# A change to a kernel

A Trainium2 kernel in Tile for eight cores. Each change is traced through the code before it is run; then its result is given, and at the end why.

## The inputs

From the reference program:

~~~python
kernel_name = 'mk_metaformer_d1_conv_nhwc512_7bcb44'
~~~

The reference program's inputs, by name, type and shape, before any split over the cores:

~~~text
x: bfloat16 [64, 14, 14, 512]
L0_conv_Wu: bfloat16 [512, 1024]
L0_conv_bu: bfloat16 [1024]
L0_conv_Wv: bfloat16 [512, 1024]
L0_conv_bv: bfloat16 [1024]
L0_conv_Wo: bfloat16 [1024, 512]
L0_conv_bo: bfloat16 [512]
L0_conv_rpe_pos_w: bfloat16 [2, 512]
L0_conv_rpe_pos_b: bfloat16 [512]
L0_conv_rpe_w1: bfloat16 [512, 512]
L0_conv_rpe_b1: bfloat16 [512]
L0_conv_rpe_w2: bfloat16 [512, 512]
L0_conv_rpe_b2: bfloat16 [512]
L0_conv_rpe_w3: bfloat16 [512, 512]
L0_conv_rpe_b3: bfloat16 [512]
L0_conv_rpe_out_w: bfloat16 [512, 1024]
L0_conv_rpe_out_b: bfloat16 [1024]
L0_ffn_fc1_w: bfloat16 [2048, 512]
L0_ffn_fc1_b: bfloat16 [2048]
L0_ffn_fc2_w: bfloat16 [256, 2048]
L0_ffn_fc2_b: bfloat16 [256]
~~~

## The kernel

This version passes the check below.

~~~python
from contextlib import ExitStack
import numpy as np
import ml_dtypes
import concourse.tile as tile
from concourse import bass, mybir
from concourse.kernels.custom_comms.mesh import (
    tile_mesh_allgather_device,
    tile_mesh_alltoall_device,
)
from concourse.libnrt import (
    PhysicalAddress,
    get_dma_mask_from_physical,
    logical_to_physical_core_id,
)
BF = mybir.dt.bfloat16
F32 = mybir.dt.float32
AF = mybir.ActivationFunctionType
OP = mybir.AluOpType
GROUPS = [list(range(8))]
ALL = ("core_a", "core_b", "hbm")
NPOS = 92
TOK = 1568
NPS = [128, 128, 128, 128, 112, 80, 80]
OFF = [0, 128, 256, 384, 512, 624, 704]
NT = len(NPS)
NS = 5
def rank_on_chip(arm, r):
    return logical_to_physical_core_id(
        arm.logical - arm.logical % 8 + r, arm.node_id_4, trn_type="TRN2"
    )
def input_shard_spec():
    return {
        "x": (ALL, None, None, None),
        "L0_ffn_fc1_w": (ALL, None),
        "L0_ffn_fc2_w": (None, ALL),
    }
def _consts():
    ident = np.eye(128, dtype=np.float32)
    sel = np.zeros((128, 128), np.float32)
    sel[:64, :64] = np.eye(64)
    sel[64:, 64:] = np.eye(64)
    half = 0.5 * ident
    neg = -0.5 * ident
    n, m = 256, 512
    pos = np.linspace(0.0, 1.0, m, dtype=np.float32) * np.float32(n - 1)
    i0 = np.clip(np.floor(pos).astype(np.int32), 0, n - 2)
    w = pos - i0.astype(np.float32)
    interp = np.zeros((m, n), np.float32)
    interp[np.arange(m), i0] += 1.0 - w
    interp[np.arange(m), i0 + 1] += w
    interp = interp.reshape(4, 128, 256).transpose(1, 0, 2).reshape(128, 1024)
    mats = np.concatenate([ident, sel, half, neg, interp], axis=1)
    q = np.minimum(np.arange(8 * NPOS), 27 * 27 - 1)
    yy, xx = 13 - q // 27, 13 - q % 27
    post = np.stack([yy, xx, np.ones_like(yy)]).astype(np.float32)
    gam = (0.999 ** (np.abs(yy) + np.abs(xx))).astype(np.float32)
    return (
        mats.astype(ml_dtypes.bfloat16),
        post.astype(ml_dtypes.bfloat16),
        gam.reshape(8 * NPOS, 1),
    )
def kernel(tc: tile.TileContext, ins: dict, outs: list) -> None:
    nc = tc.nc
    out = outs[0]
    ins = {k: v[tuple(slice(None) for _ in v.shape)] for k, v in ins.items()}
    out = out[:, :, :, :]
    mats, post, gam = _consts()
    mats_d = nc.inline_tensor(mats, name="c_mats")
    post_d = nc.inline_tensor(post, name="c_post")
    gam_d = nc.inline_tensor(gam, name="c_gam")
    A_d = nc.dram_tensor("a_all", (8 * NPOS, 128), BF)
    W_d = nc.dram_tensor("w_all", (8, 128, 1024), BF)
    with (
        tc.tile_pool(name="cst", bufs=1) as cst,
        tc.tile_pool(name="reg", bufs=1) as reg,
        tc.tile_pool(name="wk", bufs=2) as wk,
        ExitStack() as psum,
        tc.manual_schedule(engines={mybir.EngineType.PE}),
    ):
        pp = psum.enter_context(tc.tile_pool(name="ps", bufs=3, space=bass.MemoryType.PSUM))
        pp1 = psum.enter_context(tc.tile_pool(name="ps1", bufs=2, space=bass.MemoryType.PSUM))
        def bank(name):
            return pp1.tile([128, 512], F32, name=name, tag="bank")
        def bank16(name):
            return pp1.tile([128, 1024], BF, name=name, tag="bank")
        def bank2(name):
            return pp.tile([128, 2, 512], F32, name=name, tag="bank2")
        XNT, WU, WV, U, T, VS, VA = np.cumsum(
            [0, 12544, 8192, 8192, 25088, 75264, 32768]
        ).tolist()
        def at(shape, dt, off, name):
            return reg.tile(shape, dt, name=name, offset=int(off))
        mm = nc.tensor.matmul
        mhalf = cst.tile([128, 2], F32, name="mhalf")
        nc.gpsimd.memset(mhalf[:], -0.5)
        halfs = cst.tile([1, 128], BF, name="halfs")
        nc.vector.memset(halfs[:], 0.5)
        idle = cst.tile([128, 512], BF, name="idle")
        nc.vector.memset(idle[:], 0.0)
        def keep_busy(n):
            pw_ = bank2("idle_ps")[:, 0]
            for _ in range(n):
                mm(pw_, lhsT=idle[:, 0:128], rhs=idle[:], start=True, stop=True)
        pid = nc.sync.partition_id()
        mat = cst.tile([128, 1536], BF, name="mat")
        ident, sel = mat[:, 0:128], mat[:, 128:256]
        halfI, negI = mat[:, 256:384], mat[:, 384:512]
        interp = mat[:, 512:1536].rearrange("p (k c) -> p k c", k=4)
        x_sb = at([128, NT, 2, 512], BF, VA, "x_sb")
        xv = ins["x"].flatten().rearrange("(p e c) -> p e c", e=2, c=512)
        def load_x(queue, dst, t, n=1):
            src = xv[OFF[t] : OFF[t] + n * NPS[t]].rearrange("(t p) e c -> p t e c", t=n)
            queue.dma_start(out=dst[0 : NPS[t]], in_=src)
        posT = cst.tile([3, NPOS], BF, name="posT")
        gamt = cst.tile([NPOS, 1], F32, name="gamt")
        pw = at([3, 512], BF, T + 56320, "pw")
        wv = at([128, 4, 1024], BF, WV, "wv")
        wu = at([128, 4, 1024], BF, WU, "wu")
        wvv = ins["L0_conv_Wv"].rearrange("(k p) f -> p k f", p=128)
        junk0 = cst.tile([1, 2], BF, name="junk0")
        load_x(nc.sync, x_sb[:, 0:1], 0)
        load_x(nc.scalar, x_sb[:, 1:2], 1)
        nc.scalar.dma_start(out=mat[:, 0:512], in_=mats_d[:, 0:512])
        nc.scalar.dma_start(out=wv[:, 0:2], in_=wvv[:, 0:2])
        nc.scalar.dma_start(out=wv[:, 2:4], in_=wvv[:, 2:4])
        nc.scalar.activation(junk0[:], mhalf[0:1, :], AF.Silu)
        nc.sync.dma_start(out=posT[:], in_=post_d[:, bass.ds(pid * NPOS, NPOS)])
        nc.sync.dma_start(out=pw[0:2, :], in_=ins["L0_conv_rpe_pos_w"])
        nc.sync.dma_start(
            out=pw[2:3, :], in_=ins["L0_conv_rpe_pos_b"].rearrange("(o f) -> o f", o=1)
        )
        rw, rb = [], []
        for i in (1, 2, 3):
            rw.append(at([128, 4, 512], BF, T + 28672 + 4096 * (i - 1), f"rw{i}"))
            rb.append(at([NPOS, 512], BF, T + 57344 + 1024 * (i - 1), f"rb{i}"))
        row = at([128, 4, 1024], BF, T + 40960, "row")
        rob = at([NPOS, 1024], BF, T + 60416, "rob")
        def load_rw(i):
            nc.sync.dma_start(
                out=rw[i - 1][:],
                in_=ins[f"L0_conv_rpe_w{i}"].rearrange("(k p) f -> p k f", p=128),
            )
        def load_rb(i):
            nc.sync.dma_start(
                out=rb[i - 1][:], in_=ins[f"L0_conv_rpe_b{i}"].partition_broadcast(NPOS)
            )
        bvt = cst.tile([98, 1024], BF, name="bvt")
        load_rw(1)
        load_x(nc.sync, x_sb[:, 2:4], 2, 2)
        nc.sync.dma_start(out=bvt[:], in_=ins["L0_conv_bv"].partition_broadcast(98))
        load_rb(1)
        load_rw(2)
        load_rb(2)
        load_rw(3)
        load_rb(3)
        load_x(nc.sync, x_sb[:, 4:5], 4)
        load_x(nc.sync, x_sb[:, 5:7], 5, 2)
        nc.sync.dma_start(
            out=row[:],
            in_=ins["L0_conv_rpe_out_w"].rearrange("(k p) f -> p k f", p=128),
        )
        nc.sync.dma_start(out=rob[:], in_=ins["L0_conv_rpe_out_b"].partition_broadcast(NPOS))
        nc.sync.dma_start(out=gamt[:], in_=gam_d[bass.ds(pid * NPOS, NPOS), :])
        f1 = at([128, 2, 512], BF, VA + 28672, "f1")
        nc.sync.dma_start(
            out=f1[:], in_=ins["L0_ffn_fc1_w"].rearrange("(b p) c -> p b c", p=128)
        )
        f2 = at([128, 2, 256], BF, VA + 30720, "f2")
        nc.sync.dma_start(
            out=f2[:], in_=ins["L0_ffn_fc2_w"].rearrange("(b p) h -> p b h", p=128)
        )
        nc.sync.dma_start(out=mat[:, 512:1536], in_=mats_d[:, 512:1536])
        nc.sync.dma_start(
            out=wu[:], in_=ins["L0_conv_Wu"].rearrange("(k p) f -> p k f", p=128)
        )
        brow = cst.tile([24, 128], BF, name="brow")
        nc.sync.dma_start(
            out=brow[0:8, :], in_=ins["L0_conv_bu"].rearrange("(m p) -> m p", p=128)
        )
        nc.sync.dma_start(
            out=brow[8:24, :], in_=ins["L0_ffn_fc1_b"].rearrange("(m p) -> m p", p=128)
        )
        b2 = cst.tile([1, 256], BF, name="b2")
        nc.sync.dma_start(
            out=b2[:], in_=ins["L0_ffn_fc2_b"].rearrange("(o f) -> o f", o=1)
        )
        def ln_stats(src, n, eps):
            stat = wk.tile([128, 2, 6], F32, name="stat")[0:n]
            mv = wk.tile([128, 2, 4], F32, name="mv")[0:n]
            for e in range(2):
                nc.vector.bn_stats(stat[:, e, :], src[:, e, :])
            for e in range(2):
                nc.vector.bn_aggr(mv[:, e, 0:2], stat[:, e, :])
            nc.vector.tensor_scalar(mv[:, :, 2], mv[:, :, 1], eps, None, OP.add)
            nc.gpsimd.tensor_tensor(mv[:, :, 2], mv[:, :, 2], mhalf[0:n, :], OP.pow)
            return mv
        def ln_shift(mv):
            nc.vector.scalar_tensor_tensor(
                mv[:, :, 3], mv[:, :, 0], -1.0, mv[:, :, 2], OP.mult, OP.mult
            )
        xn = at([128, NT, 2, 512], BF, VA + 14336, "xn")
        xnT = at([128, 4, TOK], BF, XNT, "xnT")
        mvs = {}
        def norm_stats(t):
            mvs[t] = ln_stats(x_sb[0 : NPS[t], t], NPS[t], 1e-6)
        def norm_tile(t):
            mv = mvs[t]
            ln_shift(mv)
            for e in range(2):
                args = xn[0 : NPS[t], t, e, :], x_sb[0 : NPS[t], t, e, :]
                if t < 2:
                    nc.vector.tensor_scalar(
                        *args, mv[:, e, 2:3], mv[:, e, 3:4], OP.mult, OP.add
                    )
                elif e == 0:
                    nc.scalar.activation(
                        *args, AF.Identity, bias=mv[:, e, 3:4], scale=mv[:, e, 2:3]
                    )
                else:
                    nc.gpsimd.tensor_scalar(
                        *args, mv[:, e, 2:3], mv[:, e, 3:4], OP.mult, OP.add
                    )
        def norm_flip(t):
            tp = bank16("xtp")
            n = NPS[t]
            tpv = tp[:, 0 : 8 * n].rearrange("p (k e n) -> p k e n", k=4, e=2)
            for e in range(2):
                for k in range(4):
                    nc.tensor.transpose(
                        tpv[:, k, e, :], xn[0:n, t, e, k * 128 : (k + 1) * 128], ident[0:n, 0:n]
                    )
            dst = xnT[:, :, 2 * OFF[t] : 2 * (OFF[t] + n)].rearrange("p k (n e) -> p k e n", e=2)
            nc.scalar.copy(dst, tpv)
        a_src = at([NPOS, 8, 128], BF, T + 62464, "a_src")
        def rpe_steps():
            r = bank("r0")
            mm(r[0:NPOS, :], lhsT=posT[:], rhs=pw[:], start=True, stop=True)
            yield
            rs = None
            for i in range(4):
                if rs is None:
                    rr = r[0:NPOS, :]
                else:
                    rrt = at([NPOS, 512], F32, T + 64512 + 2048 * (i % 2), "rr")
                    rr = rrt[:]
                    nc.vector.scalar_tensor_tensor(
                        rr, r[0:NPOS, :], rs[:], rb[i - 1][:], OP.mult, OP.add
                    )
                hh = at([NPOS, 512], BF, T + 68608 + 1024 * (i % 2), "hh")
                nc.vector.tensor_scalar(hh[:], rr, 0.0, None, OP.max)
                junk = at([NPOS, 512], BF, T + 70656, "junk")
                rs = wk.tile([NPOS, 1], F32, name="rs")
                nc.scalar.activation(
                    junk[:], rr, AF.Square, scale=float(512**-0.5), accum_out=rs[:]
                )
                nc.gpsimd.tensor_scalar(rs[:], rs[:], 1e-6, None, OP.add)
                nc.gpsimd.tensor_tensor(rs[:], rs[:], mhalf[0:NPOS, 0:1], OP.pow)
                yield
                tp = bank16("rtp")
                for k in range(4):
                    nc.tensor.transpose(
                        tp[:, k * NPOS : (k + 1) * NPOS],
                        hh[:, k * 128 : (k + 1) * 128],
                        ident[0:NPOS, 0:NPOS],
                    )
                hT = at([128, 4, NPOS], BF, T + 71680 + 736 * (i % 2), "hT")
                nc.vector.tensor_copy(
                    hT[:], tp[:, 0 : 4 * NPOS].rearrange("p (k n) -> p k n", k=4)
                )
                yield
                if i < 3:
                    r = bank("r")
                    for k in range(4):
                        mm(r[0:NPOS, :], lhsT=hT[:, k, :], rhs=rw[i][:, k, :], start=(k == 0), stop=(k == 3))
                    yield
            rsg = wk.tile([NPOS, 1], F32, name="rsg")
            nc.vector.tensor_tensor(rsg[:], rs[:], gamt[:], OP.mult)
            robg = at([NPOS, 1024], BF, T + 53248, "robg")
            nc.scalar.mul(robg[:], rob[:], gamt[:])
            for n in range(2):
                pa = bank("pa")
                for k in range(4):
                    mm(
                        pa[0:NPOS, :],
                        lhsT=hT[:, k, :],
                        rhs=row[:, k, n * 512 : (n + 1) * 512],
                        start=(k == 0),
                        stop=(k == 3),
                    )
                nc.vector.scalar_tensor_tensor(
                    a_src[:, 4 * n : 4 * n + 4, :].rearrange("p s c -> p (s c)"),
                    pa[0:NPOS, :],
                    rsg[:],
                    robg[:, n * 512 : (n + 1) * 512],
                    OP.mult,
                    OP.add,
                )
            tile_mesh_alltoall_device(
                tc, A_d[:, :], a_src[:], "R p S c -> S (R p) c", replica_groups=GROUPS
            )
            for i in range(7):
                src = bass.AP(
                    tensor=A_d[:, :].tensor,
                    offset=i * 27 * 128,
                    ap=[[128, 14], [27 * 128, 21], [1, 14 * 128]],
                )
                nc.sync.dma_start(
                    out=tt[i * 14 : (i + 1) * 14].rearrange("p (s q) c -> p s (q c)", s=21), in_=src
                )
            yield
        wsrc = cst.tile([128, 1024], BF, name="wsrc")
        biasT = cst.tile([128, 24], F32, name="biasT")
        def fold_ffn():
            fT = cst.tile([128, 4, 256], BF, name="fT")
            fp = bank16("fp")
            fpv = fp[:].rearrange("p (k h) -> p k h", k=4)
            for k in range(4):
                for hb in range(2):
                    nc.tensor.transpose(
                        fpv[:, k, hb * 128 : (hb + 1) * 128], f1[:, hb, k * 128 : (k + 1) * 128], ident
                    )
            nc.scalar.copy(fT[:], fpv)
            fq = bank16("fq")
            for hb in range(2):
                for ob in range(2):
                    nc.tensor.transpose(
                        fq[:, hb * 256 + ob * 128 : hb * 256 + ob * 128 + 128],
                        f2[:, ob, hb * 128 : (hb + 1) * 128],
                        ident,
                    )
            nc.scalar.mul(wsrc[:, 512:1024], fq[:, 0:512], 0.5)
            yield
            fo = bank("fo")
            for blk in range(2):
                for k in range(4):
                    mm(
                        fo[:, blk * 256 : (blk + 1) * 256],
                        lhsT=interp[:, k, blk * 128 : (blk + 1) * 128],
                        rhs=fT[:, k, :],
                        start=(k == 0),
                        stop=(k == 3),
                    )
            nc.scalar.copy(wsrc[:, 0:512], fo[:])
            yield
            biasp = bank("biasp")
            mm(biasp[:, 0:24], lhsT=brow[:], rhs=ident[0:24, 0:24], start=True, stop=True)
            nc.vector.tensor_copy(biasT[:], biasp[:, 0:24])
            yield
        v_src = at([98, 8, 2048], BF, VS, "v_src")
        v_all = at([98, 8, 2048], BF, VA, "v_all")
        vsv = v_src[:].rearrange("p s (j c) -> p s j c", j=16)
        pvs = {}
        def v_half(i):
            b, h, n = i // 4, i // 2 % 2, i % 2
            if n == 0:
                pvs[0] = bank2("pv")
            pv = pvs[0]
            for k in range(4):
                mm(
                    pv[0:98, n, :],
                    lhsT=xnT[:, k, b * 196 + h * 98 : b * 196 + h * 98 + 98],
                    rhs=wv[:, k, n * 512 : (n + 1) * 512],
                    start=(k == 0),
                    stop=(k == 3),
                )
            if n == 0:
                return
            vpre = wk.tile([98, 1024], BF, name="vpre")
            nc.vector.tensor_add(
                vpre[:], pv[0:98].rearrange("p n c -> p (n c)"), bvt[:]
            )
            nc.scalar.activation(
                vsv[:, :, b * 2 + h, :], vpre[:].rearrange("p (s c) -> p s c", s=8), AF.Silu
            )
        u = at([128, 8 * TOK], BF, U, "u")
        def u_tiles(t, n=1):
            return u[:, 16 * OFF[t] : 16 * (OFF[t] + n * NPS[t])].rearrange(
                "p (t k c) -> p t k c", t=n, k=8
            )
        def u_block(m):
            for banks in (((0, 2), (2, 2)), ((4, 1), (5, 2))):
                pu = bank2("pu")
                for j, (t, n) in enumerate(banks):
                    lo, w = 2 * OFF[t], 2 * n * NPS[t]
                    for k in range(4):
                        mm(
                            pu[:, j, 0:w],
                            lhsT=wu[:, k, m * 128 : (m + 1) * 128],
                            rhs=xnT[:, k, lo : lo + w],
                            start=(k == 0),
                            stop=(k == 3),
                        )
                if banks[0][1] == 2:
                    nc.scalar.activation(
                        u_tiles(0, 4)[:, :, m, :],
                        pu[:].rearrange("p a (t c) -> p (a t) c", t=2),
                        AF.Silu,
                        bias=biasT[:, m : m + 1],
                    )
                else:
                    for j, (t, n) in enumerate(banks):
                        nc.scalar.activation(
                            u_tiles(t, n)[:, :, m, :],
                            pu[:, j, 0 : 2 * n * NPS[t]].rearrange("p (t c) -> p t c", t=n),
                            AF.Silu,
                            bias=biasT[:, m : m + 1],
                        )
        tt = at([98, 21 * 14, 128], BF, T, "tt")
        rpe = rpe_steps()
        step = lambda: next(rpe, None)
        fold = fold_ffn()
        fstep = lambda: next(fold)
        S, N, F = (
            lambda t: lambda: norm_stats(t),
            lambda t: lambda: norm_tile(t),
            lambda t: lambda: norm_flip(t),
        )
        plan = {
            2: [F(1)],
            3: [step],
            4: [step, step, N(2)],
            6: [F(2), step, S(3)],
            7: [step, step],
            8: [N(3)],
            9: [step, S(4)],
            10: [F(3), step, N(4)],
            11: [step],
            12: [S(5)],
            14: [F(4), N(5)],
            16: [F(5), S(6)],
            18: [N(6)],
            20: [F(6)],
            24: [fstep],
            27: [fstep],
            29: [fstep],
        }
        with tc.manual_schedule(engines={mybir.EngineType.DVE}):
            norm_stats(0)
            keep_busy(12)
            step()
            norm_stats(1)
            norm_tile(0)
            norm_flip(0)
            keep_busy(2)
            step()
            step()
            norm_tile(1)
            keep_busy(2)
            v_half(0)
            keep_busy(2)
            step()
            norm_stats(2)
            step()
            v_half(1)
        for i in range(2, 32):
            for f in plan.get(i, ()):
                f()
            v_half(i)
        while step():
            pass
        tile_mesh_alltoall_device(tc, v_all[:], v_src[:], replica_groups=GROUPS)
        tile_mesh_allgather_device(
            tc, W_d[:, :, :], wsrc[:], "R p f -> S R p f", replica_groups=GROUPS
        )
        for m in range(4):
            u_block(m)
        xr = [at([128, 4, 2, 512], BF, WV, "xr0"), at([128, 3, 2, 512], BF, VS + 25088, "xr1")]
        load_x(nc.sync, xr[1][:, 0:1], 4)
        load_x(nc.sync, xr[1][:, 1:3], 5, 2)
        load_x(nc.sync, xr[0][:], 0, 4)
        bot = cst.tile([128, 512], BF, name="bot")
        nc.sync.dma_start(out=bot[:], in_=ins["L0_conv_bo"].partition_broadcast(128))
        yc = at([128, 196, 64], BF, VS, "yc")
        vav = v_all[:].rearrange("p r (b j) -> p (r b) j", b=8)
        for g in range(16):
            pc = bank2("pc")
            pcv = pc[:, :, 0:392].rearrange("p a (c q) -> p a c q", c=2)
            for cc in range(4):
                c = 4 * g + cc
                for h in range(2):
                    for hi in range(2):
                        mm(
                            pcv[hi * 64 : (hi + 1) * 64, cc // 2, cc % 2, :],
                            lhsT=vav[:, :, h * 128 + c + 64 * hi],
                            rhs=tt[:, 98 * h : 98 * h + 196, c + 64 * hi],
                            start=(h == 0),
                            stop=(h == 1),
                        )
            dst = yc[:, :, 4 * g : 4 * g + 4].rearrange("p q (a c) -> p a c q", a=2)
            if g % 2 == 0:
                nc.vector.tensor_copy(dst, pcv)
            else:
                nc.scalar.copy(dst, pcv)
        wo = at([128, 8, 512], BF, T + 61440, "wo")
        nc.sync.dma_start(
            out=wo[:], in_=ins["L0_conv_Wo"].rearrange("(k p) f -> p k f", p=128)
        )
        wg = at([128, 8, 1024], BF, T + 45056, "wg")
        nc.sync.dma_start(out=wg[:], in_=W_d[:, :, :].rearrange("r p f -> p r f"))
        xb = at([128, NT, 2, 512], BF, T + 26624, "xb")
        for t in range(NT):
            for e in range(2):
                n = NPS[t]
                nc.gpsimd.tensor_add(xb[0:n, t, e, :], xr[t // 4][0:n, t % 4, e, :], bot[0:n])
        yt = at([128, 64, 196], BF, T, "yt")
        for g in range(14):
            py = bank2("py")
            for a in range(2):
                pyv = py[:, a, 0:448].rearrange("p (q b) -> p q b", q=7)
                for q in range(7):
                    for hi in range(2):
                        mm(
                            pyv[hi * 64 : (hi + 1) * 64, q, :],
                            lhsT=yc[:, 195 - g * 14 - a * 7 - q, :],
                            rhs=sel[:, hi * 64 : (hi + 1) * 64],
                            start=True,
                            stop=True,
                        )
            dst = yt[:, :, g * 14 : (g + 1) * 14].rearrange("p b (a q) -> p a q b", a=2)
            src = py[:, :, 0:448].rearrange("p a (q b) -> p a q b", q=7)
            if g % 7 in (1, 3, 5):
                nc.vector.tensor_copy(dst, src)
            else:
                nc.scalar.copy(dst, src)
        y_all = at([128, 8, TOK], BF, VA, "y_all")
        tile_mesh_alltoall_device(
            tc, y_all[:], yt[:].rearrange("p (s b) q -> p s (b q)", s=8), replica_groups=GROUPS
        )
        for m in range(4, 8):
            u_block(m)
        llT = at([128, 2, 784], BF, T + 69632, "llT")
        outv = out.flatten().rearrange("(r p e f) -> p r e f", r=8, e=2, f=512)
        wfs, sms, hTs, mvs = {}, {}, {}, {}
        nc.scalar.activation(junk0[:], u[0:1, 8 * TOK - 2 :], AF.Gelu)
        psum.close()
        pool_pd = psum.enter_context(tc.tile_pool(name="ps_pd", bufs=2, space=bass.MemoryType.PSUM))
        pool_ph = psum.enter_context(tc.tile_pool(name="ps_ph", bufs=2, space=bass.MemoryType.PSUM))
        pool_pl = psum.enter_context(tc.tile_pool(name="ps_pl", bufs=1, space=bass.MemoryType.PSUM))
        pool_po = psum.enter_context(tc.tile_pool(name="ps_po", bufs=3, space=bass.MemoryType.PSUM))
        def gate(t, k0=0, k1=8):
            tl = u_tiles(t)[:, 0, k0:k1]
            lo, hi = 2 * OFF[t], 2 * (OFF[t] + NPS[t])
            nc.vector.tensor_mul(tl, tl, y_all[:, k0:k1, lo:hi])
        def wo_half(t, e):
            n = NPS[t]
            zt = u_tiles(t)[:, 0].rearrange("p k (n e) -> p k e n", e=2)
            po = pool_po.tile([128, 512], F32, name="po", tag="po")
            for k in range(8):
                mm(po[0:n, :], lhsT=zt[:, k, e, :], rhs=wo[:, k, :], start=(k == 0), stop=(k == 7))
            if e == 0:
                wfs[t] = at([128, 2, 512], F32, T + 4096 * (t % 5), "wf")[0:n]
            nc.vector.tensor_add(wfs[t][:, e], po[0:n, :], xb[0:n, t, e])
            if e == 1:
                mvs[t] = ln_stats(wfs[t], n, 1e-5)
        def norm2(t):
            n = NPS[t]
            wf, mv = wfs[t], mvs[t]
            tn = at([128, 2, 512], BF, T + 20480 + 2048 * (t % 2), "tn")[0:n]
            ln_shift(mv)
            for h in range(2):
                nc.vector.tensor_scalar(
                    tn[:, h, :], wf[:, h, :], mv[:, h, 2:3], mv[:, h, 3:4], OP.mult, OP.add
                )
            nc.gpsimd.tensor_add(wf, wf, tn)
            rows = at([128, 256, 2], F32, T + 72768, "rows")[0:n]
            nc.vector.tensor_add(rows.rearrange("p c two -> p (c two)"), tn[:, 0], tn[:, 1])
            sms[t] = at([128, 256], BF, T + 24576 + 512 * (t % 2), "blocksum")[0:n]
            nc.vector.tensor_add(sms[t], rows[:, :, 0], rows[:, :, 1])
        def ll_tile(t):
            n = NPS[t]
            pl = pool_pl.tile([128, 512], F32, name="pl")
            plv = pl[:, 0 : 2 * n].rearrange("p (b n) -> p b n", b=2)
            for blk in range(2):
                mm(
                    plv[:, blk, :],
                    lhsT=sms[t][:, blk * 128 : (blk + 1) * 128],
                    rhs=halfI[0:n, 0:n],
                    start=True,
                    stop=True,
                )
            nc.scalar.copy(llT[:, :, OFF[t] : OFF[t] + n], plv)
        def fc1(t, m4, late=False):
            n = NPS[t]
            if m4 == 0:
                hTs[t] = at([128, 16, 128], BF, VS + 4096 * (t % 4), "hT2")[:, :, 0:n]
            hT2 = hTs[t]
            if late:
                ph = pool_po.tile([128, 512], F32, name="ph", tag="po")
            else:
                ph = pool_ph.tile([128, 512], F32, name="ph")
            for m in range(4 * m4, 4 * m4 + 4):
                rr, hb = m // 2, m % 2
                for blk in range(2):
                    lo = blk * 256 + hb * 128
                    mm(
                        ph[:, (m % 4) * n : (m % 4 + 1) * n],
                        lhsT=wg[:, rr, lo : lo + 128],
                        rhs=llT[:, blk, OFF[t] : OFF[t] + n],
                        start=(blk == 0),
                        stop=(blk == 1),
                    )
            for m in range(4 * m4, 4 * m4 + 4):
                nc.scalar.activation(
                    hT2[:, m, :],
                    ph[:, (m % 4) * n : (m % 4 + 1) * n],
                    AF.Gelu,
                    bias=biasT[:, 8 + m : 9 + m],
                )
        def fc2(t, parts=1):
            n = NPS[t]
            ts = slice(OFF[t], OFF[t] + n)
            w = 256 // parts
            pieces = []
            ot = at([128, parts, 2, w, 2], BF, T + 40960 + 2048 * (t % 2), "ot")[0:n]
            for part in range(parts):
                cs = slice(part * w, (part + 1) * w)
                pd = pool_pd.tile([128, 512], F32, name="pd")
                for m in range(16):
                    rr, hb = m // 2, m % 2
                    lo = 512 + hb * 256 + part * w
                    mm(pd[0:n, 0:w], lhsT=hTs[t][:, m, :], rhs=wg[:, rr, lo : lo + w], start=(m == 0), stop=False)
                mm(pd[0:n, 0:w], lhsT=halfs[:, 0:n], rhs=b2[:, cs], start=False, stop=False)
                blks = range(2) if parts == 1 else (part,)
                for blk in blks:
                    lo = (blk - blks[0]) * 128
                    mm(
                        pd[0:n, lo : lo + 128],
                        lhsT=llT[:, blk, ts],
                        rhs=negI,
                        start=False,
                        stop=(blk == blks[-1]),
                    )
                for e in range(2):
                    nc.vector.tensor_tensor(
                        ot[:, part, e],
                        wfs[t][:, e, 2 * cs.start : 2 * cs.stop].rearrange("p (c two) -> p c two", two=2),
                        pd[0:n, 0:w].unsqueeze(2).to_broadcast([n, w, 2]),
                        OP.add,
                    )
                fs = slice(2 * cs.start, 2 * cs.stop)
                pieces.append(
                    (
                        ot[:, part].rearrange("p e c two -> p (e c two)"),
                        part * 1024 // parts,
                        fs,
                        cc.sems[t % NS + part],
                    )
                )
            send_out(t, pieces)
        slots = []
        for off in (XNT, XNT + 14336, VS + 16384, VS + 30720, VS + 45056):
            slots.append(at([128, 7, 1024], BF, off, "slot")[:])
        def send_out(t, pieces):
            pairs = slice(OFF[t], OFF[t] + NPS[t])
            for arm in tc.SwitchCoreId([mybir.EngineType.Pool, mybir.EngineType.SP], n=128):
                phys = [rank_on_chip(arm, r) for r in range(8)]
                rank = arm.logical % 8
                masks = [get_dma_mask_from_physical(p, phys[0]) for p in phys]
                to = PhysicalAddress.from_phys(phys[0])
                if rank == 0 and t % NS == 0:
                    cc.wait_entry_barrier(synchronizes=cc.shared_outs)
                for mine, lo, fs, sem in pieces:
                    land = slots[t % NS][0 : NPS[t], :, lo : lo + 2 * (fs.stop - fs.start)]
                    if rank:
                        cc.remote_dma(
                            land[:, rank - 1],
                            mine,
                            remote_sem=sem,
                            pid=to.pnc,
                            routing_id=to.rid,
                            dma_engine_mask=masks[rank],
                        )
                        continue
                    nc.sync.dma_start(
                        out=outv[pairs, 0, :, fs], in_=mine.rearrange("p (e f) -> p e f", e=2)
                    )
                    cc.wait_inc(
                        sem, sum(bin(m).count("1") for m in masks[1:]), acquire=[land]
                    )
                    src = land.rearrange("p r (e f) -> p r e f", e=2)
                    for e in range(2) if len(pieces) > 1 else (slice(0, 2),):
                        nc.sync.dma_start(out=outv[pairs, 1:8, e, fs], in_=src[:, :, e])
        def gather(stream, n, sems):
            return tc.collective(
                replica_groups=GROUPS, shared_outs=slots[0:n], sems=sems, stream=stream
            )
        with tc.manual_schedule(
            engines={mybir.EngineType.PE, mybir.EngineType.DVE, mybir.EngineType.Pool}
        ):
            gate(0, 0, 4)
            gate(0, 4, 8)
            for t in range(1, 5):
                gate(t)
            wo_half(0, 0)
            wo_half(0, 1)
            gate(5)
            norm2(0)
            wo_half(1, 0)
            wo_half(1, 1)
            gate(6)
            wo_half(2, 0)
            ll_tile(0)
            norm2(1)
            with gather("a", NS, NS) as cc:
                for t in range(4):
                    if t == 0:
                        fc1(t, 0)
                        fc1(t, 1)
                    wo_half(t + 2, 1)
                    norm2(t + 2)
                    fc1(t, 2)
                    fc1(t, 3)
                    wo_half(t + 3, 0)
                    ll_tile(t + 1)
                    if t == 3:
                        fc1(4, 0, True)
                        fc1(4, 1, True)
                        fc2(3)
                        break
                    fc2(t)
                    fc1(t + 1, 0)
                    fc1(t + 1, 1)
                ll_tile(5)
                fc1(4, 2)
                fc1(4, 3)
                wo_half(6, 1)
                fc2(4)
                norm2(6)
                fc1(5, 0, True)
                fc1(5, 1, True)
            with gather("b", 2, 3) as cc:
                fc1(5, 2)
                fc1(5, 3)
                fc2(5)
                ll_tile(6)
                fc1(6, 0, True)
                fc1(6, 1, True)
                fc1(6, 2)
                fc1(6, 3)
                fc2(6, 2)
~~~

## The check

Each version is built for the chip and then run in the instruction-level simulator with its race detector on. The run must end, and the outputs must be finite and agree with the reference within bounds. A version can fail by a data race, a semaphore race, a deadlock, NaN or inf, wrong values, a read of memory that it has not written, or a refusal by the build. The simulator fills memory that was never written with NaN and refuses most reads of bytes that still belong to an earlier tile. Tile gives a tile its slot at its first write; tiles of one tag take their slots in the order in which the code first writes them, while other ready work may be reordered; a deadlock over slots is found when the kernel is built.

## Change 1, to the kernel above

~~~diff
--- before.py
+++ after.py
@@ -40,7 +40,6 @@
     sel[:64, :64] = np.eye(64)
     sel[64:, 64:] = np.eye(64)
     half = 0.5 * ident
-    neg = -0.5 * ident
     n, m = 256, 512
     pos = np.linspace(0.0, 1.0, m, dtype=np.float32) * np.float32(n - 1)
     i0 = np.clip(np.floor(pos).astype(np.int32), 0, n - 2)
@@ -49,7 +48,7 @@
     interp[np.arange(m), i0] += 1.0 - w
     interp[np.arange(m), i0 + 1] += w
     interp = interp.reshape(4, 128, 256).transpose(1, 0, 2).reshape(128, 1024)
-    mats = np.concatenate([ident, sel, half, neg, interp], axis=1)
+    mats = np.concatenate([ident, sel, half, interp], axis=1)
     q = np.minimum(np.arange(8 * NPOS), 27 * 27 - 1)
     yy, xx = 13 - q // 27, 13 - q % 27
     post = np.stack([yy, xx, np.ones_like(yy)]).astype(np.float32)
@@ -93,8 +92,6 @@
         mm = nc.tensor.matmul
         mhalf = cst.tile([128, 2], F32, name="mhalf")
         nc.gpsimd.memset(mhalf[:], -0.5)
-        halfs = cst.tile([1, 128], BF, name="halfs")
-        nc.vector.memset(halfs[:], 0.5)
         idle = cst.tile([128, 512], BF, name="idle")
         nc.vector.memset(idle[:], 0.0)
         def keep_busy(n):
@@ -102,10 +99,10 @@
             for _ in range(n):
                 mm(pw_, lhsT=idle[:, 0:128], rhs=idle[:], start=True, stop=True)
         pid = nc.sync.partition_id()
-        mat = cst.tile([128, 1536], BF, name="mat")
+        mat = cst.tile([128, 1408], BF, name="mat")
         ident, sel = mat[:, 0:128], mat[:, 128:256]
-        halfI, negI = mat[:, 256:384], mat[:, 384:512]
-        interp = mat[:, 512:1536].rearrange("p (k c) -> p k c", k=4)
+        halfI = mat[:, 256:384]
+        interp = mat[:, 384:1408].rearrange("p (k c) -> p k c", k=4)
         x_sb = at([128, NT, 2, 512], BF, VA, "x_sb")
         xv = ins["x"].flatten().rearrange("(p e c) -> p e c", e=2, c=512)
         def load_x(queue, dst, t, n=1):
@@ -120,7 +117,7 @@
         junk0 = cst.tile([1, 2], BF, name="junk0")
         load_x(nc.sync, x_sb[:, 0:1], 0)
         load_x(nc.scalar, x_sb[:, 1:2], 1)
-        nc.scalar.dma_start(out=mat[:, 0:512], in_=mats_d[:, 0:512])
+        nc.scalar.dma_start(out=mat[:, 0:384], in_=mats_d[:, 0:384])
         nc.scalar.dma_start(out=wv[:, 0:2], in_=wvv[:, 0:2])
         nc.scalar.dma_start(out=wv[:, 2:4], in_=wvv[:, 2:4])
         nc.scalar.activation(junk0[:], mhalf[0:1, :], AF.Silu)
@@ -169,7 +166,7 @@
         nc.sync.dma_start(
             out=f2[:], in_=ins["L0_ffn_fc2_w"].rearrange("(b p) h -> p b h", p=128)
         )
-        nc.sync.dma_start(out=mat[:, 512:1536], in_=mats_d[:, 512:1536])
+        nc.sync.dma_start(out=mat[:, 384:1408], in_=mats_d[:, 384:1408])
         nc.sync.dma_start(
             out=wu[:], in_=ins["L0_conv_Wu"].rearrange("(k p) f -> p k f", p=128)
         )
@@ -180,10 +177,8 @@
         nc.sync.dma_start(
             out=brow[8:24, :], in_=ins["L0_ffn_fc1_b"].rearrange("(m p) -> m p", p=128)
         )
-        b2 = cst.tile([1, 256], BF, name="b2")
-        nc.sync.dma_start(
-            out=b2[:], in_=ins["L0_ffn_fc2_b"].rearrange("(o f) -> o f", o=1)
-        )
+        b2 = cst.tile([128, 256], BF, name="b2")
+        nc.sync.dma_start(out=b2[:], in_=ins["L0_ffn_fc2_b"].partition_broadcast(128))
         def ln_stats(src, n, eps):
             stat = wk.tile([128, 2, 6], F32, name="stat")[0:n]
             mv = wk.tile([128, 2, 4], F32, name="mv")[0:n]
@@ -566,6 +561,13 @@
             nc.vector.tensor_add(rows.rearrange("p c two -> p (c two)"), tn[:, 0], tn[:, 1])
             sms[t] = at([128, 256], BF, T + 24576 + 512 * (t % 2), "blocksum")[0:n]
             nc.vector.tensor_add(sms[t], rows[:, :, 0], rows[:, :, 1])
+            low = at([128, 256], F32, T + 25600, "low")[0:n]
+            nc.vector.scalar_tensor_tensor(low, sms[t], -0.5, b2[0:n], OP.mult, OP.add)
+            for e in range(2):
+                we = wf[:, e].rearrange("p (c two) -> p c two", two=2)
+                nc.gpsimd.scalar_tensor_tensor(
+                    we, low.unsqueeze(2).to_broadcast([n, 256, 2]), 0.5, we, OP.mult, OP.add
+                )
         def ll_tile(t):
             n = NPS[t]
             pl = pool_pl.tile([128, 512], F32, name="pl")
@@ -608,7 +610,6 @@
                 )
         def fc2(t, parts=1):
             n = NPS[t]
-            ts = slice(OFF[t], OFF[t] + n)
             w = 256 // parts
             pieces = []
             ot = at([128, parts, 2, w, 2], BF, T + 40960 + 2048 * (t % 2), "ot")[0:n]
@@ -618,17 +619,12 @@
                 for m in range(16):
                     rr, hb = m // 2, m % 2
                     lo = 512 + hb * 256 + part * w
-                    mm(pd[0:n, 0:w], lhsT=hTs[t][:, m, :], rhs=wg[:, rr, lo : lo + w], start=(m == 0), stop=False)
-                mm(pd[0:n, 0:w], lhsT=halfs[:, 0:n], rhs=b2[:, cs], start=False, stop=False)
-                blks = range(2) if parts == 1 else (part,)
-                for blk in blks:
-                    lo = (blk - blks[0]) * 128
                     mm(
-                        pd[0:n, lo : lo + 128],
-                        lhsT=llT[:, blk, ts],
-                        rhs=negI,
-                        start=False,
-                        stop=(blk == blks[-1]),
+                        pd[0:n, 0:w],
+                        lhsT=hTs[t][:, m, :],
+                        rhs=wg[:, rr, lo : lo + w],
+                        start=(m == 0),
+                        stop=(m == 15),
                     )
                 for e in range(2):
                     nc.vector.tensor_tensor(
@@ -702,32 +698,37 @@
             ll_tile(0)
             norm2(1)
             with gather("a", NS, NS) as cc:
-                for t in range(4):
-                    if t == 0:
-                        fc1(t, 0)
-                        fc1(t, 1)
+                fc1(0, 0)
+                fc1(0, 1)
+                for t in range(3):
                     wo_half(t + 2, 1)
                     norm2(t + 2)
                     fc1(t, 2)
                     fc1(t, 3)
-                    wo_half(t + 3, 0)
+                    if t < 2:
+                        wo_half(t + 3, 0)
                     ll_tile(t + 1)
-                    if t == 3:
-                        fc1(4, 0, True)
-                        fc1(4, 1, True)
-                        fc2(3)
-                        break
                     fc2(t)
                     fc1(t + 1, 0)
                     fc1(t + 1, 1)
-                ll_tile(5)
+                fc1(3, 2)
+                fc1(3, 3)
+                wo_half(5, 0)
+                ll_tile(4)
+                fc2(3)
+                wo_half(5, 1)
+                fc1(4, 0)
+                fc1(4, 1)
+                norm2(5)
+                wo_half(6, 0)
                 fc1(4, 2)
                 fc1(4, 3)
                 wo_half(6, 1)
+                ll_tile(5)
                 fc2(4)
                 norm2(6)
-                fc1(5, 0, True)
-                fc1(5, 1, True)
+                fc1(5, 0)
+                fc1(5, 1)
             with gather("b", 2, 3) as cc:
                 fc1(5, 2)
                 fc1(5, 3)
~~~

### Trace

1. The diff, in its order.
 - `_consts`: `neg` is dropped, so `mats` loses 128 columns.
 - `halfs` (1x128 bf16) and its memset are removed.
 - `mat` goes from 1536 to 1408 columns, `negI` is removed, `interp` moves to 384:1408.
 - The two DMAs into `mat` become 0:384 and 384:1408.
 - `b2` goes from [1,256] to [128,256], filled by a partition broadcast.
 - `norm2`: new tile `low` at T+25600, one DVE op, and two Pool ops that update `wf` in place.
 - `fc2`: `ts`, the bias matmul and the `negI` matmuls are removed; `stop` moves to m == 15.
 - Schedule: the t loop has 3 trips with an unrolled tail. `norm2(5)`, `wo_half(5/6, …)` and `ll_tile(4/5)` move, and fc1(4,·) and fc1(5,·) take tag `ph` instead of `po`.

2. Constants. The concatenation gives 128+128+128+1024 = 1408 columns, equal to the new `mat` width and to the end of the second DMA. `interp` as 4 x 256 = 1024 columns starts at 384, where `half` ends. `halfI = mat[:, 256:384]` lies inside the first DMA. No printed line still names `negI`, `halfs`, `neg` or `ts`.

3. Space. `cst` loses 256 bytes with `halfs` and 256 with `mat`. `b2` had 512 bytes per partition already and keeps 512. The pool does not grow.

4. Algebra. Before, pd held fc2 + 0.5·b2 + (0.5·sms)·(-0.5), since `llT` is `sms` through `halfI` and `negI` is -0.5. That is fc2 + 0.5·b2 - 0.25·sms. Now `low` = sms·(-0.5) + b2, and `we` = low·0.5 + we, which adds -0.25·sms + 0.5·b2. Each of the 256 columns is repeated over `two`, as pd is by `.to_broadcast([n, w, 2])`. It is added for both e, as pd is. The terms agree, and `low` is fp32, so rounding is no worse.

5. Is wf changed before something needs its old value? The stats are taken in `wo_half(t, 1)`. In `norm2`, the DVE ops that make `tn` read `wf` first; then Pool runs `nc.gpsimd.tensor_add(wf, wf, tn)`, then the two new ops. After that only `fc2` reads `wfs[t]`, on DVE. All are tracked tile accesses, so Tile puts semaphores on DVE to Pool and on Pool to DVE. Pool to Pool stays on the same partitions, hence on the same Q7 core, but what orders it is that these are tracked tile accesses too, for which Tile adds the waits.

6. Does `low` land on live bytes? It is 256·4 = 1024 bytes, T+25600 to T+26624. `blocksum` covers 24576 to 25600 (two of 512), and `xb` starts at 26624. `tn` ends at 24576, `yt` at 25088. The earlier owner of these bytes is `tt`, last read by the conv matmuls, long before `norm2(0)`. The fit is exact, without overlap.

7. `low` has one place and is written every `norm2`. On trip 0 nothing older than `tt` holds it. For norm2(1), DVE must wait for the Pool reads of `low` from norm2(0). Those Pool reads need only norm2(0)'s DVE work, which precedes. For norm2(6), the reads of norm2(5) sit on Pool before ln_stats(6)'s pow and fc2(4)'s send, all earlier in code order. No edge points to later code.

8. Operands. DVE op: in0 `sms` bf16, in1 `b2[0:n]` bf16, out fp32, all SBUF from partition 0, so no quadrant mismatch. Pool op: in0 a step-0 broadcast of `low` [n,256,2], scalar 0.5 immediate, in1 and out the same view of `wf` [n,256,2], all SBUF. PSUM is not touched by Pool. Whether the builder takes `scalar_tensor_tensor` on Pool is not stated by the Trainium skill; the kernel shows `tensor_scalar` and `tensor_tensor` there. No printed line forbids it, and it stays the weakest point.

9. `b2` is written for 128 partitions by its DMA; n is at most 128. `partition_broadcast` on a 1-D input has the form used for `bot`.

10. PSUM group in `fc2`. m = 0 has start, m = 15 has stop, 16 matmuls into pd[0:n, 0:w]. For parts = 2, w = 128, and each part takes its own pd tile. `cs` is still defined and used by `fs`. The group is complete and every element read was written.

11. Order of the schedule. Calls run: wo(0,0..1), norm2(0), wo(1,0..1), wo(2,0), ll(0), norm2(1). Then t=0: wo(2,1), norm2(2), fc1(0,2..3), wo(3,0), ll(1), fc2(0), fc1(1,0..1). t=1: wo(3,1), norm2(3), wo(4,0), ll(2), fc2(1), fc1(2,0..1). t=2: wo(4,1), norm2(4), ll(3), fc2(2), fc1(3,0..1). Tail: fc1(3,2..3), wo(5,0), ll(4), fc2(3), wo(5,1), fc1(4,0..1), norm2(5), wo(6,0), fc1(4,2..3), wo(6,1), ll(5), fc2(4), norm2(6), fc1(5,0..1). Every tile 0 to 6 gets both halves, one norm2, one ll, four fc1 and one fc2 (the last ones under gather "b").

12. Reuse under that order.
 - `wf` at t % 5: wf(5) follows fc2(0), wf(6) follows fc2(1).
 - `blocksum` at t % 2: sms(5) replaces sms(3) after ll(3), sms(6) replaces sms(4) after ll(4).
 - `hT2` at t % 4: fc1(4,0) follows fc2(0), fc1(5,0) follows fc2(1).
 - `mv` with 2 buffers: mv(5) is read by norm2(5) before wo(6,1) makes mv(6).
 Each predecessor's last reader comes earlier in code.

13. Could slots deadlock the in-order engines? `ph` has 2 banks; each fc1 is freed by Gelu on ACT, which needs only that fc1 and an `hT2` place. fc1(4,0) needs llT(4), from ll(4) earlier in code. `pl` has one bank, freed by an ACT copy. `po` has three, freed by the DVE add of the same `wo_half`. DVE's fc2(3) adds need PE's fc2(3), before wo(5,1) on both engines. ll(5) needs norm2(5), which needs wo(5,1). The order is acyclic. Six matmul tiles of different pools still sum to 2+2+1+3 = 8 banks.

14. Sends. `send_out` order by t is 0,1,2,3,4 in "a" and 5,6 in "b", unchanged. Semaphores t % 5 + part: 0..4, then 0, 1, 2. The new Pool work lies before or between sends; it waits on local DVE and Pool work alone, so it cannot hold a remote core forever. The removed matmuls carried reads of `llT` and `b2` only; no other instruction leaned on their waits.

15. Weighing. The algebra matches, the layout is exact, and the new order keeps every reuse behind its last reader. The riskiest access is the in-place Pool update of `wf` from the single `low`, closed by the tracked `low` and `wf` accesses and by `fc2` reading `wfs[t]` later in code. The remaining doubt is Pool's acceptance of the fused op. The forecast is a pass, with a build refusal as the likeliest failure.

Verdict before the run: it passes the check (chance of passing: 81 in 100).

### Result

The version was refused by the build.

~~~text
ValueError: I-1672: Engine Pool is invalid for TensorScalarPtr instruction. Must be DVE. A scalar_tensor_tensor runs only on the Vector engine (DVE), and the compiler refuses the program. Use nc.vector.scalar_tensor_tensor
~~~

## Trying a fix

Step 8 named this weak point. I-1672 refuses `nc.gpsimd.scalar_tensor_tensor`, which `norm2` gained for the `wf` update: its TensorScalarPtr instruction must be on DVE, not Pool. The repair issues it from `nc.vector`, keeping the fold and its operands. No other printed line puts this op on Pool.

~~~diff
--- before.py
+++ after.py
@@ -566,5 +566,5 @@
             for e in range(2):
                 we = wf[:, e].rearrange("p (c two) -> p c two", two=2)
-                nc.gpsimd.scalar_tensor_tensor(
+                nc.vector.scalar_tensor_tensor(
                     we, low.unsqueeze(2).to_broadcast([n, 256, 2]), 0.5, we, OP.mult, OP.add
                 )
~~~

Every `scalar_tensor_tensor` is then on DVE. Both updates of `wf` now wait for Pool's `tensor_add(wf, wf, tn)`, whose inputs come from earlier DVE work, so no cycle arises; `fc2` reads `wf` later on DVE. `low` still ends at T+26624, where `xb` starts, and no tile is added. The step-0 broadcast operand has a precedent in `fc2`. What remains is a fault of the new schedule that the refusal hid, which the recount of reuses makes unlikely. Chance of passing: 88 in 100.

The patched version passed the check.

The run confirms that the refusal lay in the engine of that one call, and that no further fault of the new layout or schedule fails the check; the patched version was not run on a chip. The patch cures the fault for the check. It gives up a part of the change: the two `wf` updates leave Pool and join the in-order work of DVE. Pool might keep them as `tensor_add`, with `low` scaled by 0.5 first; no run shown tried that form.

## Why change 1 failed

The rule that decides the case, a fused `scalar_tensor_tensor` belongs to the Vector engine, comes from the message. Before the change nothing could break it: `norm2` gave Pool only the plain `nc.gpsimd.tensor_add(wf, wf, tn)`, and the bias and the block sums reached `pd` through matmuls on PE. The DVE line that makes `low` was legal as written.

On a chip. The build refuses this version, so no program exists and nothing reaches a chip.

The trace in hindsight. Step 8 went wrong in how it weighed its doubt. It let the op stand with "No printed line forbids it", while calling it the weakest point; the absence of a prohibition was taken as permission. The printed code carried a hint: each other `scalar_tensor_tensor`, in `ln_shift`, `rpe_steps` and the new `low` line, goes through `nc.vector`, while Pool arithmetic is otherwise written with plain `tensor_add`, `tensor_scalar` and `tensor_tensor`. That is evidence, not proof.

Step 15 named the right doubt as the likeliest failure, yet ranked it below a pass.

Smaller slips, none of which bears on the refusal: step 13 speaks of "Six matmul tiles" for pools whose bank counts are 2+2+1+3 = 8. The total is right, the word six is not. Step 13 also has every `po` tile freed by the DVE add of a `wo_half`, but `fc1(6, 0, True)` and `fc1(6, 1, True)` still take `po`, and their tiles are freed by the Gelu on ACT. Step 1 has all of fc1(4,·) and fc1(5,·) move from `po` to `ph`, but only their parts 0 and 1 did; parts 2 and 3 used `ph` already. Step 11's list of calls leaves out fc1(0,0..1), fc1(1,2..3) and fc1(2,2..3), which the code does make, so its count of four fc1 per tile holds. Step 14 says that the removed matmuls read `llT` and `b2` only; they also read `halfs` and `negI`. The algebra of step 4 holds for the patched version too, which passed with the same operands and scalars.

To carry over. When a change puts an instruction on an engine that the kernel has never used for it, treat the engine as unproven; a fused `scalar_tensor_tensor` belongs on the Vector engine, and if the work is to stay on Pool it must be written with ops that Pool takes, for example with the scale applied in an op of its own.
